# Separate scratch columns for the abs-max reductions in the FFN weight preparation of a transformer-layer kernel

A Trainium2 kernel in raw Bass, reviewed for correctness before it was run.

## The reference

~~~python
import numpy as np
import jax
import jax.numpy as jnp
def _softmax(x, axis=-1):
    return jax.nn.softmax(x, axis=axis)
def _gelu(x):
    return jax.nn.gelu(x, approximate=True)
def _silu(x):
    return jax.nn.silu(x)
def _sigmoid(x):
    return jax.nn.sigmoid(x)
def _layernorm(x, axis=-1, eps=1e-05):
    m = jnp.mean(x, axis=axis, keepdims=True)
    v = jnp.var(x, axis=axis, keepdims=True)
    return (x - m) / jnp.sqrt(v + eps)
def _scatter_add(tgt, idx, src, axis=0):
    return tgt.at[idx].add(src)
def _segment_sum(src, seg, n):
    return jax.ops.segment_sum(src, seg, n)
kernel_name = 'mk_sandwich_d1_jaxref_r4_3d54b5'
def setup_inputs(seed: int=0):
    np.random.seed(seed)
    _w = jnp.asarray
    def _L0_attn_setup():
        import jax, jax.numpy as jnp
        import numpy as np
        D_M = 256
        D_K = 256
        D_V = 256
        key = jax.random.key(seed)
        k1, k2, k3 = jax.random.split(key, 3)
        t = jax.random.normal(k1, (4, 512, D_M), dtype=jnp.float32)
        W_qkv = jax.random.normal(k2, (2 * D_K + D_V, D_M), dtype=jnp.float32) * (1.0 / np.sqrt(D_M))
        b_qkv = jax.random.normal(k3, (2 * D_K + D_V,), dtype=jnp.float32) * 0.01
        return {'t': t, 'W_qkv': W_qkv, 'b_qkv': b_qkv}
    _L0_attn_in = _L0_attn_setup()
    def _L0_ffn_setup():
        import jax, jax.numpy as jnp
        import numpy as np
        DIM = 256
        HIDDEN = 768
        SCALE = 1.0 / 127.0
        def _dequant(w_int, dtype):
            return w_int.astype(dtype) * jnp.asarray(SCALE, dtype)
        key = jax.random.key(seed)
        k_x, k_g, k_u, k_d = jax.random.split(key, 4)
        x = jax.random.normal(k_x, (4, 512, DIM), dtype=jnp.float32)
        w_gate = jax.random.randint(k_g, (HIDDEN, DIM), -127, 128, dtype=jnp.int32)
        w_up = jax.random.randint(k_u, (HIDDEN, DIM), -127, 128, dtype=jnp.int32)
        w_down = jax.random.randint(k_d, (DIM, HIDDEN), -127, 128, dtype=jnp.int32)
        return {'x': x, 'w_gate': w_gate, 'w_up': w_up, 'w_down': w_down}
    _L0_ffn_in = _L0_ffn_setup()
    _d = {'L0_attn_t': _L0_attn_in['t'], 'L0_attn_W_qkv': _L0_attn_in['W_qkv'], 'L0_attn_b_qkv': _L0_attn_in['b_qkv'], 'L0_ffn_w_gate': _L0_ffn_in['w_gate'], 'L0_ffn_w_up': _L0_ffn_in['w_up'], 'L0_ffn_w_down': _L0_ffn_in['w_down']}
    _x0 = _d['L0_attn_t']
    _d['L0_attn_t'] = jax.random.normal(jax.random.fold_in(jax.random.key(seed), 1), (16, 1024, 256), dtype=_x0.dtype)
    del _x0
    return _d
def reference(L0_attn_t, L0_attn_W_qkv, L0_attn_b_qkv, L0_ffn_w_gate, L0_ffn_w_up, L0_ffn_w_down):
    def _L0_attn_ref(t, W_qkv, b_qkv):
        import jax, jax.numpy as jnp
        import numpy as np
        D_M = 256
        D_K = 256
        D_V = 256
        qkv = jnp.einsum('bnd,ed->bne', t, W_qkv) + b_qkv
        Q = qkv[:, :, :D_K]
        K = qkv[:, :, D_K:2 * D_K]
        V = qkv[:, :, 2 * D_K:]
        scores = jnp.einsum('bqd,bkd->bqk', Q, K) / jnp.sqrt(jnp.float32(D_K)).astype(Q.dtype)
        attn = jax.nn.softmax(scores, axis=-1)
        return jnp.einsum('bqk,bkv->bqv', attn, V)
    def _L0_ffn_ref(x, w_gate, w_up, w_down):
        import jax, jax.numpy as jnp
        import numpy as np
        DIM = 256
        HIDDEN = 768
        SCALE = 1.0 / 127.0
        def _dequant(w_int, dtype):
            return w_int.astype(dtype) * jnp.asarray(SCALE, dtype)
        wg = _dequant(w_gate, x.dtype)
        wu = _dequant(w_up, x.dtype)
        wd = _dequant(w_down, x.dtype)
        gate = jnp.einsum('bsd,hd->bsh', x, wg)
        up = jnp.einsum('bsd,hd->bsh', x, wu)
        h = jax.nn.silu(gate) * up
        return jnp.einsum('bsh,dh->bsd', h, wd)
    x = L0_attn_t
    x = x + _layernorm(_L0_attn_ref(_layernorm(x, axis=-1), L0_attn_W_qkv, L0_attn_b_qkv), axis=-1)
    x = x + _layernorm(_L0_ffn_ref(_layernorm(x, axis=-1), L0_ffn_w_gate, L0_ffn_w_up, L0_ffn_w_down), axis=-1)
    return x
_drawn_inputs = setup_inputs
def setup_inputs(seed=0):
    import zlib
    import numpy as np
    out = dict(_drawn_inputs(seed))
    spreads = {}
    factors = {}
    for name, (base, spread) in spreads.items():
        noise = np.random.default_rng([zlib.crc32(name.encode()), seed]).standard_normal(out[name].shape)
        drawn = base * np.exp(spread * noise) if base else spread * noise
        out[name] = jnp.asarray(drawn.astype(out[name].dtype))
    for name, factor in factors.items():
        out[name] = (out[name] * factor).astype(out[name].dtype)
    return out
~~~

## The kernel before

This version failed with a data race:

~~~text
RaceCondition: Single-core race (core 0)
WRITE(am) without proper synchronization with prior op READ(am) which is DVE instruction #84, but this WRITE is only synchronized with DVE instructions through #83.
Prior Instruction I-5141 : DVE TensorTensor wait:S[v_w]>=27 out=[dt.float32@am_set+2:[[6, 128], [1, 1]]] in=[dt.float32@am_set+2:[[6, 128], [1, 1]], dt.float32@am_set+5:[[6, 128], [1, 1]]] op=AluOpType.max  update:S[v_w]++1
Current Instruction I-5143 : DVE TensorReduce out=[dt.float32@am_set+5:[[6, 128], [1, 1]]] in=[dt.float32@hf_set:[[1536, 128], [256, 2], [1, 256]]] op=AluOpType.max axis=AxisListType.XY apply_absolute_value=True  update:S[v_w]++1
~~~

~~~python
import concourse.bass as bass
from concourse import mybir
from contextlib import ExitStack
import math
B, N, D, F = 16, 1024, 256, 768
NT = N // 128
NC = F // 128
EPS = 1e-5
SCALE = 1.0 / 127.0
XS = 2.0 ** 11
LNP = 15.0 * math.log(2.0)
OS = 2.0 ** -25
ZS = 2.0 ** -20
class Queues:
    def __init__(self):
        self.ops = {e: [] for e in ("pe", "act", "dve", "pool", "sp")}
        self.count = {}
    def put(self, engine, fn, waits=(), sig=None, step=1):
        got = None
        if sig is not None:
            self.count[sig] = self.count.get(sig, 0) + step
            got = (sig, self.count[sig])
        self.ops[engine].append((fn, [w for w in waits if w is not None], sig, step))
        return got
    def play(self, engine, handle, sems, part, seen, *args):
        for fn, waits, sig, step in part:
            for name, value in waits:
                if seen.get(name, 0) < value:
                    handle.wait_ge(sems[name], value)
                    seen[name] = value
            inst = fn(handle, *args)
            if sig is not None:
                inst.then_inc(sems[sig], step)
def sandwich(nc, x_d, wqkv_d, b_d, wg_d, wu_d, wd_d, out_d):
    f32 = mybir.dt.float32
    f16 = mybir.dt.float16
    i32 = mybir.dt.int32
    ALU = mybir.AluOpType
    ACT = mybir.ActivationFunctionType
    AX = mybir.AxisListType
    ctx = ExitStack()
    with ctx:
        def sb(name, shape, dt=f32):
            return ctx.enter_context(nc.sbuf_tensor(name, shape, dt))
        def pb(name, shape):
            return ctx.enter_context(nc.psum_tensor(name, shape, f32))
        X = [sb(f"X{i}", [128, NT, D]) for i in range(2)]
        xh, xl = sb("xh", [128, NT, D], f16), sb("xl", [128, NT, D], f16)
        xTh, xTl = sb("xTh", [128, 2, N], f16), sb("xTl", [128, 2, N], f16)
        zTh, zTl = sb("zTh", [128, 2, N], f16), sb("zTl", [128, 2, N], f16)
        P = sb("P", [128, 3, N])
        PTh, PTl = sb("PTh", [128, NT, 512], f16), sb("PTl", [128, NT, 512], f16)
        oTh, oTl = sb("oTh", [128, 2, 512], f16), sb("oTl", [128, 2, 512], f16)
        yTh, yTl = sb("yTh", [128, 2, 512], f16), sb("yTl", [128, 2, 512], f16)
        xn = sb("xn", [128, NT, D])
        yt = sb("yt", [128, 4, D])
        yn = sb("yn", [128, 4, D])
        hf = sb("hf", [128, 3, 512])
        gs = sb("gs", [128, NC, D])
        ft = sb("ft", [128, 4, D])
        Ah, Al = sb("Ah", [128, 2, D], f16), sb("Al", [128, 2, D], f16)
        Vh, Vl = sb("Vh", [128, 2, D], f16), sb("Vl", [128, 2, D], f16)
        Gh, Gl = sb("Gh", [128, 2, F], f16), sb("Gl", [128, 2, F], f16)
        Uh, Ul = sb("Uh", [128, 2, F], f16), sb("Ul", [128, 2, F], f16)
        Wh, Wl = sb("Wh", [128, NC, D], f16), sb("Wl", [128, NC, D], f16)
        cb = sb("cb", [128, 2])
        bq = sb("bq", [128, 2])
        b1 = sb("b1", [1, 3 * D])
        bvb = sb("bvb", [128, D])
        one1 = sb("one1", [1, 128])
        ones = sb("ones", [128, 1])
        mhalf = sb("mhalf", [128, NT])
        ident = sb("ident", [128, 128])
        fl = sb("fl", [128, 8])
        flag = sb("flag", [1, 1], i32)
        am = sb("am", [128, 6])
        ax = sb("ax", [1, 6])
        pw = sb("pw", [1, 16])
        sc1 = sb("sc1", [128, 6])
        sc2 = sb("sc2", [128, 6])
        zw = sb("zw", [128, 2, 512])
        mxs = sb("mxs", [128, 4])
        st1, mv1, rs1 = sb("st1", [128, NT, 6]), sb("mv1", [128, NT, 2]), sb("rs1", [128, NT])
        st2, mv2, rs2 = sb("st2", [128, 4, 6]), sb("mv2", [128, 4, 2]), sb("rs2", [128, 4])
        st3, mv3, rs3 = sb("st3", [128, 4, 6]), sb("mv3", [128, 4, 2]), sb("rs3", [128, 4])
        st4, mv4, rs4 = sb("st4", [128, 4, 6]), sb("mv4", [128, 4, 2]), sb("rs4", [128, 4])
        nmx = sb("nmx", [128, 4])
        rsum = sb("rsum", [128, 8])
        rinv = sb("rinv", [128, 8])
        SB = [pb("S0", [128, 1024]), pb("S1", [128, 1024])]
        TB = [pb("T0", [128, 512]), pb("T1", [128, 512])]
        OB = [pb("O0", [128, 512]), pb("O1", [128, 512])]
        q = Queues()
        put = q.put
        sfree = [(), ()]
        tfree = [(), ()]
        ofree = [(), ()]
        tturn = [0]
        def tbank():
            i = tturn[0] % 2
            tturn[0] += 1
            return i
        def split(src, hi, lo, ready, after=(), scale=None):
            if scale is None:
                h = put("act", lambda e: e.activation(hi, src, ACT.Copy), [ready, *after], "a_hi")
                l = put("dve", lambda e: e.tensor_tensor(out=lo, in0=src, in1=hi, op=ALU.subtract),
                        [ready, h, *after], "v_lo")
            else:
                h = put("act", lambda e: e.activation(hi, src, ACT.Copy, scale=scale), [ready, *after], "a_hi")
                l = put("dve", lambda e: e.scalar_tensor_tensor(out=lo, in0=src, scalar=scale, in1=hi,
                                                               op0=ALU.mult, op1=ALU.subtract),
                        [ready, h, *after], "v_lo")
            return h, l
        def mm3(pe, out, pairs, start=True, stop=True):
            terms = []
            for sh, sl, mh, ml in pairs:
                terms += [(sh, mh), (sh, ml), (sl, mh)]
            for i, (s, m) in enumerate(terms):
                last = pe.matmul(out, s, m, start=(start and i == 0), stop=(stop and i == len(terms) - 1))
            return last
        wq_s = X[1][:, 0:6, :]
        stage = [gs[:, 0:4, :], gs[:, 4:6, :], ft[:, :, :], hf[:, 0, :].rearrange("p (c d) -> p c d", d=D)]
        d_t = [yt[:, 0:3, :].rearrange("p a b -> p (a b)"), yn[:, 0:3, :].rearrange("p a b -> p (a b)")]
        l_w = put("act", lambda e: e.dma_start(wq_s, wqkv_d.rearrange("(c p) d -> p c d", p=128)), (), "d_wqkv", 16)
        l_b = put("act", lambda e: e.dma_start(b1[:, :], b_d.rearrange("(a n) -> a n", a=1)), (), "d_bias", 16)
        loads = {}
        def load_x(b, after=()):
            loads[b] = put("sp", lambda e: e.dma_start(X[b % 2][:, :, :], x_d[b, :, :].rearrange("(p t) d -> p t d", t=NT)),
                           after, f"d_x{b % 2}", 16)
        halves = [put("sp", lambda e, h=h: e.dma_start(
            X[0][:, 4 * h:4 * h + 4, :], x_d[0, :, :].rearrange("(p t) d -> p t d", t=NT)[:, 4 * h:4 * h + 4, :]), (), f"d_x0{'ab'[h]}", 16)
            for h in range(2)]
        for w, (dram, name) in enumerate(((wg_d, "d_g"), (wu_d, "d_u"))):
            for n, (c0, c1) in enumerate(((0, 4), (4, 6))):
                l = put("sp", lambda e, w=w, n=n, c0=c0, c1=c1, dram=dram: e.dma_start(
                    stage[2 * w + n].bitcast(i32), dram[c0 * 128:c1 * 128, :].rearrange("(c p) d -> p c d", p=128)), (), name, 16)
            if w == 0:
                l_g = l
        l_u = l
        for i in range(2):
            l_d = put("sp", lambda e, i=i: e.dma_start(d_t[i].bitcast(i32), wd_d[i * 128:(i + 1) * 128, :]), (), "d_d", 16)
        c_id = put("pool", lambda e: e.memset(ident[:, :], 0.0), (), "p_const")
        c_id = put("pool", lambda e: e.affine_select(out=ident[:, :], in_=ident[:, :], compare_op=ALU.not_equal,
                                                     fill=1.0, base=0, pattern=[[-1, 128]], channel_multiplier=1),
                   [c_id], "p_const")
        c_on = put("pool", lambda e: e.memset(ones[:, :], 1.0), (), "p_const")
        c_on = put("pool", lambda e: e.memset(one1[:, :], 1.0), (), "p_const")
        c_on = put("pool", lambda e: e.memset(mhalf[:, :], -0.5), (), "p_const")
        last = {}
        def norm_stats(srcs, st, mv, ts, waits, after):
            got = [put("dve", lambda e, s=s, t=t: e.bn_stats(st[:, t, :], s), w, "v_st") for s, t, w in zip(srcs, ts, waits)]
            for t, a, w in zip(ts, got, after):
                m = put("dve", lambda e, t=t: e.bn_aggr(mv[:, t, :], st[:, t, :]), [a, w], "v_mv")
            return m
        def inv_std(rs, mv, eps, waits, sig, mul=None):
            a = put("pool", lambda e: e.tensor_scalar(rs, mv, scalar1=eps, scalar2=mul, op0=ALU.add,
                                                      **({} if mul is None else {"op1": ALU.mult})), waits, sig)
            return put("pool", lambda e: e.tensor_tensor(out=rs, in0=rs, in1=mhalf[:, 0:rs.shape[1]], op=ALU.pow),
                       [a, c_on], sig)
        def stats1(b, parts=((0, NT),)):
            X_ = X[b % 2]
            for t0, t1 in parts:
                ready = halves[t0 // 4] if b == 0 else loads[b]
                m = norm_stats([X_[:, t, :] for t in range(t0, t1)], st1, mv1, range(t0, t1), [[ready]] * NT,
                               [last.get(f"xn{t}") for t in range(t0, t1)])
                r = inv_std(rs1[:, t0:t1], mv1[:, t0:t1, 1], EPS, [m], "p_rs1", XS ** -2)
                for t in range(t0, t1):
                    last[f"rs1_{t}"] = r
        def xnorm(b):
            X_ = X[b % 2]
            for t in range(NT):
                last[f"xn{t}"] = put("dve", lambda e, t=t: e.tensor_scalar(
                    xn[:, t, :], X_[:, t, :], scalar1=mv1[:, t, 0:1], scalar2=rs1[:, t:t + 1],
                    op0=ALU.subtract, op1=ALU.mult), [last[f"rs1_{t}"], last.get(f"xl{t}"), last.get("xT_pe")], "v_xn")
            last["xnorm_of"] = {**last.get("xnorm_of", {}), b: last[f"xn{NT - 1}"]}
        stats1(0, ((0, 4), (4, 8)))
        xnorm(0)
        pa = SB[0].rearrange("p (a n) -> p a n", a=2)[:, :, 0:D]
        for di in range(2):
            m_A = put("pe", lambda e, di=di, **_: [
                e.matmul(pa[:, di, :], wq_s[:, c, di * 128:(di + 1) * 128], wq_s[:, 2 + c, :],
                         start=(c == 0), stop=(c == 1)) for c in range(2)][-1], [l_w], "t_w")
        pb_, pc_ = OB[0], OB[1]
        for c in range(2):
            m = put("pe", lambda e, c=c, **_: e.matmul(pb_[:, c:c + 1], b1[0:1, c * 128:(c + 1) * 128], one1[0:1, 0:1],
                                                  start=True, stop=True), [l_b, c_on], "t_w")
        v0 = put("dve", lambda e: e.tensor_copy(bq[:, :], pb_[:, 0:2]), [m], "v_w")
        for dj in range(2):
            m = put("pe", lambda e, dj=dj, **_: [
                e.matmul(pc_[:, dj:dj + 1], wq_s[:, 2 + c, dj * 128:(dj + 1) * 128], bq[:, c:c + 1],
                         start=(c == 0), stop=(c == 1)) for c in range(2)][-1], [l_w, v0], "t_w")
        m_b = put("pe", lambda e, **_: e.matmul(pc_[:, 256:512], one1[0:1, :], b1[0:1, 2 * D:3 * D], start=True, stop=True),
                [c_on], "t_w")
        def abs_max(n, src, waits, factor=1.0):
            m = put("dve", lambda e: e.tensor_reduce(am[:, n:n + 1], src, axis=AX.XY if len(src.shape) == 3 else AX.X,
                                                     op=ALU.max, apply_absolute_value=True), waits, "v_w")
            if factor != 1.0:
                m = put("dve", lambda e: e.tensor_scalar(am[:, n:n + 1], am[:, n:n + 1], scalar1=factor, scalar2=None,
                                                         op0=ALU.mult), [m], "v_w")
            return m
        def powers(c0, c1, bank, free, ready, floor):
            n = c1 - c0
            m = put("pe", lambda e, **_: [e.matmul(bank[0:1, (c - c0) * 128:(c - c0 + 1) * 128], am[:, c:c + 1], ident[:, :],
                                                   start=True, stop=True) for c in range(c0, c1)][-1],
                    [ready, c_id, *free], "t_w")
            v = put("dve", lambda e: e.tensor_reduce(
                ax[0:1, c0:c1], bank[0:1, 0:n * 128].rearrange("p (a n) -> p a n", n=128), axis=AX.X, op=ALU.max), [m], "v_w")
            v = put("dve", lambda e: e.tensor_scalar(ax[0:1, c0:c1], ax[0:1, c0:c1], scalar1=floor, scalar2=None,
                                                     op0=ALU.max), [v], "v_w")
            up, down_ = pw[0:1, 2 * c0:2 * c0 + n], pw[0:1, 2 * c0 + n:2 * c0 + 2 * n]
            v = put("dve", lambda e: e.tensor_scalar(up.bitcast(i32), ax[0:1, c0:c1].bitcast(i32),
                                                     scalar1=0x7F800000, scalar2=None, op0=ALU.bitwise_and), [v], "v_w")
            v = put("dve", lambda e: e.reciprocal(down_, up), [v], "v_w")
            m = put("pe", lambda e, **_: e.matmul(bank[:, 384:384 + 2 * n], one1[0:1, :], pw[0:1, 2 * c0:2 * c0 + 2 * n],
                                                  start=True, stop=True), [v, c_on], "t_w")
            return m, [bank[:, 384 + i:385 + i] for i in range(2 * n)]
        def scaled(dst, src, k, waits):
            return put("dve", lambda e: e.tensor_scalar(dst, src, scalar1=k, scalar2=None, op0=ALU.mult), waits, "v_w")
        abs_max(1, wq_s[:, 4:6, :], [l_w])
        x0 = abs_max(0, pa, [m_A])
        x1 = abs_max(5, pc_[:, 0:2], [m_b], 2.0 ** -10)
        x1 = put("dve", lambda e: e.tensor_tensor(out=am[:, 0:1], in0=am[:, 0:1], in1=am[:, 5:6], op=ALU.max), [x0, x1], "v_w")
        m, (pA, pV, iA, iV) = powers(0, 2, pb_, (v0,), x1, 2.0 ** -100)
        sA, sC, sS, sV, eps2, iV_ = (sc1[:, n:n + 1] for n in range(6))
        for dst, src, k in ((sA, iA, 2.0 ** 14), (sC, iA, 2.0 ** 5), (sS, pA, 2.0 ** -20), (sV, iV, 2.0 ** 14),
                            (iV_, iV, 1.0), (eps2, iV, EPS ** 0.5)):
            s1_ok = scaled(dst, src, k, [m])
        s2_ok = put("dve", lambda e: e.tensor_tensor(out=eps2, in0=eps2, in1=eps2, op=ALU.mult), [s1_ok], "v_w")
        A_ok = sfree[0] = split(pa, Ah[:, :, :], Al[:, :, :], s1_ok, scale=sA)
        bias_ok = scaled(cb[:, :], pc_[:, 0:2], sC, [s1_ok])
        v2 = scaled(bvb[:, :], pc_[:, 256:512], iV_, [s1_ok])
        ofree[0], ofree[1] = (s1_ok,), (v2,)
        def transposed(blocks, out_h, out_l, ready, after=(), bank=None, scale=None):
            if bank is None:
                k = tbank()
                ps, free = TB[k], tfree[k]
            else:
                k, ps, free = None, *bank
            n = len(blocks)
            m = put("pe", lambda e, **_: [
                e.transpose(ps[:, j * 128:(j + 1) * 128], blk, ident[:, :]) for j, blk in enumerate(blocks)][-1],
                    [*ready, *free], "t_tr")
            src = ps[:, 0:n * 128]
            if len(out_h.shape) == 3:
                src = src.rearrange("p (a b) -> p a b", a=out_h.shape[1])
            h, l = split(src, out_h, out_l, m, after, scale)
            if bank is None:
                tfree[k] = (h, l)
            return m, (h, l)
        V_ok = []
        def value_weights():
            for di in range(2):
                _, ok = transposed([wq_s[:, 4 + c, di * 128:(di + 1) * 128] for c in range(2)],
                                   Vh[:, di, :], Vl[:, di, :], [l_w, c_id, s1_ok], scale=sV)
            V_ok.extend(ok)
        def xsplit(b, ts):
            for t in ts:
                h = put("act", lambda e, t=t: e.activation(xh[:, t, :], xn[:, t, :], ACT.Copy),
                        [last[f"xn{t}"], last.get("PV")], "a_xh")
                last[f"xl{t}"] = put("pool", lambda e, t=t: e.tensor_tensor(
                    out=xl[:, t, :], in0=xn[:, t, :], in1=xh[:, t, :], op=ALU.subtract), [h, last.get("PV")], "p_xl")
            last["xhat"] = last[f"xl{ts[-1]}"]
        def xtrans(b, t, bank=None):
            last["xT_pe"], last[f"xT{t // 4}"] = transposed(
                [xn[:, t + j, d * 128:(d + 1) * 128] for d in range(2) for j in range(2)],
                xTh[:, :, t * 128:(t + 2) * 128], xTl[:, :, t * 128:(t + 2) * 128],
                [last[f"xn{t + 1}"], c_id], [last.get("S")], bank)
        def zproj(b, g):
            for dj in range(2):
                k = tbank()
                m = put("pe", lambda e, k=k, dj=dj, **_: mm3(e, TB[k][:, :], [
                    (Ah[:, di, dj * 128:(dj + 1) * 128], Al[:, di, dj * 128:(dj + 1) * 128],
                     xTh[:, di, g * 512:(g + 1) * 512], xTl[:, di, g * 512:(g + 1) * 512]) for di in range(2)]),
                        [*A_ok, *last[f"xT{g}"], *tfree[k]], "t_z")
                hi, lo = zTh[:, dj, g * 512:(g + 1) * 512], zTl[:, dj, g * 512:(g + 1) * 512]
                h = put("act", lambda e, k=k, dj=dj, hi=hi: e.activation(hi, TB[k][:, :], ACT.Identity, bias=cb[:, dj:dj + 1],
                                                                        scale=ZS), [m, bias_ok, last.get("S")], "a_hi")
                w = put("dve", lambda e, k=k, dj=dj: e.tensor_scalar(zw[:, dj, :], TB[k][:, :], scalar1=ZS, scalar2=cb[:, dj:dj + 1],
                                                                   op0=ALU.mult, op1=ALU.add), [m, h, bias_ok, last.get(f"zw{dj}")], "v_zw")
                l = put("pool", lambda e, dj=dj, hi=hi, lo=lo: e.tensor_tensor(out=lo, in0=zw[:, dj, :], in1=hi, op=ALU.subtract),
                        [w, h, last.get("S")], "p_zl")
                last[f"zw{dj}"] = l
                tfree[k] = (h, w)
            last[f"z{g}"] = (h, l)
        def scores(b, g, t):
            i = (4 * g + t)
            k, col = i % 2, i * 128
            m = None
            for half in range(2):
                m = put("pe", lambda e, half=half, **_: mm3(e, SB[k][:, half * 512:(half + 1) * 512], [
                    (zTh[:, dj, col:col + 128], zTl[:, dj, col:col + 128],
                     xTh[:, dj, half * 512:(half + 1) * 512], xTl[:, dj, half * 512:(half + 1) * 512]) for dj in range(2)]),
                        [*last[f"z{g}"], *last[f"xT{half}"], *sfree[k]], "t_S")
            last["S"] = m
            c = i % 4
            x = put("dve", lambda e: e.tensor_reduce(mxs[:, c:c + 1], SB[k][:, :], axis=AX.X, op=ALU.max, negate=True),
                    [m], "v_max")
            x = put("dve", lambda e: e.tensor_scalar(nmx[:, c:c + 1], mxs[:, c:c + 1], scalar1=sS, scalar2=LNP,
                                                     op0=ALU.mult, op1=ALU.add), [x, last.get(f"exp{c}")], "v_max")
            last[f"max{i}"] = x
            last[f"Sm{i}"] = m
        def expo(b, g, t):
            i = 4 * g + t
            k, c, pbuf = i % 2, i % 4, i % 3
            e_ = put("act", lambda e: e.activation(P[:, pbuf, :], SB[k][:, :], ACT.Exp, bias=nmx[:, c:c + 1], scale=sS,
                                                  accum_out=rsum[:, i:i + 1]),
                     [last[f"max{i}"], last.get(f"PT{pbuf}"), last.get("wprep"), last.get(f"rinv{g}")], "a_exp")
            sfree[k] = (e_,)
            last[f"exp{c}"] = e_
            last[f"e{i}"] = e_
        def ptrans(b, g, t):
            i = 4 * g + t
            pbuf = i % 3
            for half in range(2):
                m, ok = transposed([P[:, pbuf, (4 * half + j) * 128:(4 * half + j + 1) * 128] for j in range(4)],
                                   PTh[:, 4 * half:4 * half + 4, t * 128:(t + 1) * 128],
                                   PTl[:, 4 * half:4 * half + 4, t * 128:(t + 1) * 128],
                                   [last[f"e{i}"]], [last.get("PV"), last.get("DN")])
                last[f"PTok{half}"] = ok
            last[f"PT{pbuf}"] = m
        def pv(b, g, between=None):
            last[f"rinv{g}"] = put("dve", lambda e: e.reciprocal(rinv[:, 4 * g:4 * g + 4], rsum[:, 4 * g:4 * g + 4]),
                                   [last[f"e{4 * g + 3}"], last.get(f"Y{g}")], "v_rinv")
            for dh in range(2):
                for q0 in range(0, NT, 4):
                    if between:
                        between(2 * dh + q0 // 4)
                    m = put("pe", lambda e, dh=dh, q0=q0, **_: mm3(e, OB[dh][:, :], [
                        (xh[:, kt, dh * 128:(dh + 1) * 128], xl[:, kt, dh * 128:(dh + 1) * 128],
                         PTh[:, kt, :], PTl[:, kt, :]) for kt in range(q0, q0 + 4)], q0 == 0, q0 == 4),
                            [*last[f"PTok{q0 // 4}"], last["xhat"], *ofree[dh]], "t_PV")
                last[f"PVm{dh}"] = m
            last["PV"] = m
        def pv_out(b, g, dhs=(0, 1)):
            for dh in dhs:
                h, l = split(OB[dh][:, :], oTh[:, dh, :], oTl[:, dh, :], last[f"PVm{dh}"], [last.get("Yp")], OS)
                ofree[dh] = (h, l)
                last["oT"] = (h, l)
        def ymm(b, g, ts, banks, between=None):
            todo = []
            for t0 in ts[::2]:
                pair = []
                for t in (t0, t0 + 1):
                    if t == 3 and between:
                        between()
                    out, free, setfree = banks(t)
                    m = put("pe", lambda e, t=t, out=out, **_: mm3(e, out, [
                        (oTh[:, dh, t * 128:(t + 1) * 128], oTl[:, dh, t * 128:(t + 1) * 128],
                         Vh[:, dh, :], Vl[:, dh, :]) for dh in range(2)]),
                            [*last["oT"], *V_ok, *free], "t_Y")
                    pair.append((t, out))
                last["Yp"] = m
                todo.append((m, pair, setfree))
            last["Ytodo"] = todo
        def after_y(b, g):
            X_ = X[b % 2]
            for m, pair, setfree in last["Ytodo"]:
                ys = []
                for t, out in pair:
                    i = 4 * g + t
                    ys.append(put("dve", lambda e, t=t, i=i, out=out: e.scalar_tensor_tensor(
                        out=yt[:, t, :], in0=out, scalar=rinv[:, i:i + 1], in1=bvb[:, :], op0=ALU.mult, op1=ALU.add),
                            [m, last[f"rinv{g}"], last.get(f"yadd{t}"), last.get("wprep"), bias_ok], "v_y"))
                last[f"Y{g}"] = ys[-1]
                setfree(ys[-1])
                ts = [t for t, _ in pair]
                mv = norm_stats([yt[:, t, :] for t in ts], st2, mv2, ts, [[y] for y in ys], [last.get(f"yadd{t}") for t in ts])
                yield
            r = inv_std(rs2[:, :], mv2[:, :, 1], eps2, [mv, s2_ok], "p_rs2")
            yield
            for t in range(4):
                i = 4 * g + t
                n = put("dve", lambda e, t=t: e.tensor_scalar(
                    yt[:, t, :], yt[:, t, :], scalar1=mv2[:, t, 0:1], scalar2=rs2[:, t:t + 1],
                    op0=ALU.subtract, op1=ALU.mult), [r], "v_yn")
                last[f"yadd{t}"] = put("pool", lambda e, t=t, i=i: e.tensor_tensor(
                    out=X_[:, i, :], in0=X_[:, i, :], in1=yt[:, t, :], op=ALU.add),
                    [n, last["xnorm_of"][b]], "p_x2")
                if t == 1:
                    yield
            yield
            for t0 in (0, 2):
                ts = (t0, t0 + 1)
                mv = norm_stats([X_[:, 4 * g + t, :] for t in ts], st3, mv3, ts, [[last[f"yadd{t}"]] for t in ts],
                                [last.get(f"yn{t}") for t in ts])
                yield
            r = inv_std(rs3[:, :], mv3[:, :, 1], EPS, [mv], "p_rs3", XS ** -2)
            yield
            for t in range(4):
                i = 4 * g + t
                last[f"yn{t}"] = put("dve", lambda e, t=t, i=i: e.tensor_scalar(
                    yn[:, t, :], X_[:, i, :], scalar1=mv3[:, t, 0:1], scalar2=rs3[:, t:t + 1],
                    op0=ALU.subtract, op1=ALU.mult), [r, last.get(f"ynT{t}")], "v_yn2")
                if t == 1:
                    yield
        def ytrans(b, g, banks=(None, None)):
            for t in (1, 3):
                m, ok = transposed(
                    [yn[:, t - 1, 0:128], yn[:, t, 0:128], yn[:, t - 1, 128:256], yn[:, t, 128:256]],
                    yTh[:, :, (t - 1) * 128:(t + 1) * 128], yTl[:, :, (t - 1) * 128:(t + 1) * 128],
                    [last[f"yn{t}"]], [last.get("GU")], banks[t // 2])
                last[f"ynT{t}"] = last[f"ynT{t - 1}"] = m
            last["yT"] = ok
        def passes(e, out, terms, start=True, stop=True):
            for i, (s_, m_) in enumerate(terms):
                last_ = e.matmul(out, s_, m_, start=(start and i == 0), stop=(stop and i == len(terms) - 1))
            return last_
        def gate_up(b, g, c):
            k, r = c % 2, c % 3
            for n, (wh, wl) in enumerate(((Gh, Gl), (Uh, Ul))):
                cs = slice(c * 128, (c + 1) * 128)
                m = put("pe", lambda e, three, n=n, wh=wh, wl=wl: passes(
                    e, SB[k][:, n * 512:(n + 1) * 512],
                    [(wh[:, di, cs], yTh[:, di, :]) for di in range(2)] +
                    [(wl[:, di, cs], yTh[:, di, :]) for di in range(2) if three], stop=False),
                        [last["yT"][0], *sfree[k]], "t_GU")
                m = put("pe", lambda e, three, n=n, wh=wh: passes(
                    e, SB[k][:, n * 512:(n + 1) * 512], [(wh[:, di, cs], yTl[:, di, :]) for di in range(2)], start=False),
                        [last["yT"][1]], "t_GU")
                if n == 0:
                    s = put("act", lambda e: e.activation(hf[:, r, :], SB[k][:, 0:512], ACT.Silu, scale=sc2[:, 3:4]),
                            [m, last["sc2"], last.get("wprep"), last.get(f"hl{r}"), last.get(f"hh{r}")], "a_silu")
            last["GU"] = m
            p = put("dve", lambda e: e.scalar_tensor_tensor(out=hf[:, r, :], in0=SB[k][:, 512:1024], scalar=sc2[:, 4:5],
                                                            in1=hf[:, r, :], op0=ALU.mult, op1=ALU.mult), [m, s], "v_h")
            sfree[k] = (s, p)
            last[f"p{c}"] = p
            for d in ([c - 1] if c else []) + ([c] if c == NC - 1 else []):
                hsplit(g, d)
        def hsplit(g, c):
            r, p = c % 3, last[f"p{c}"]
            hh = put("act", lambda e: e.activation(PTh[:, c, :], hf[:, r, :], ACT.Copy),
                     [p, last["PV"], last.get("DN")], "a_hh")
            eng = "dve" if c >= NC - 2 - (g == 0) else "pool"
            hl = put(eng, lambda e: e.tensor_tensor(out=PTl[:, c, :], in0=hf[:, r, :], in1=PTh[:, c, :], op=ALU.subtract),
                     [p, hh, last["PV"], last.get("DN")], "v_hl" if eng == "dve" else "p_hl")
            last[f"hh{r}"], last[f"hl{r}"] = hh, hl
            last[f"hT{c}"] = (hh, hl)
        def down(b, g, between=None, at_once=False):
            X_ = X[b % 2]
            done, outs = [], {}
            for t in range(4):
                if t == 3 and between:
                    between()
                k = t // 2
                out = OB[k][:, (t % 2) * 256:(t % 2) * 256 + 256]
                for c0, c1 in (((0, NC - 3), (NC - 3, NC - 2), (NC - 2, NC - 1), (NC - 1, NC)) if t == 0 else ((0, NC),)):
                    ts_ = slice(t * 128, (t + 1) * 128)
                    m = put("pe", lambda e, three, out=out, c0=c0, c1=c1, ts_=ts_: passes(
                        e, out, [(h_[:, c, ts_], w_[:, c, :]) for c in range(c0, c1)
                                 for h_, w_ in ((PTh, Wh), (PTl, Wh), *(((PTh, Wl),) if three else ()))],
                        c0 == 0, c1 == NC),
                            [*last[f"hT{c1 - 1}"], *ofree[k]], "t_DN")
                last["DN"] = m
                outs[t] = out
                if t % 2 == 0:
                    continue
                ts = (t - 1, t)
                mv = norm_stats([outs[u] for u in ts], st4, mv4, ts, [[m]] * 2, [last.get(f"fn{u}") for u in ts])
                r = inv_std(rs4[:, t - 1:t + 1], mv4[:, t - 1:t + 1, 1], sc2[:, 5:6], [mv, last["sc2"], last.get(f"fn{t}")], "p_rs4")
                done += [(m, r, outs[u]) for u in ts]
                if at_once:
                    down_end(b, g, done, ts)
            last["down"] = (b, g, done)
        def down_end(b, g, done, ts=range(4)):
            X_ = X[b % 2]
            final = len(ts) == 2
            for t in ts:
                i, k = 4 * g + t, t // 2
                m, r, out = done[t]
                n = put("dve", lambda e, t=t, out=out: e.tensor_scalar(
                    ft[:, t, :], out, scalar1=mv4[:, t, 0:1], scalar2=rs4[:, t:t + 1],
                    op0=ALU.subtract, op1=ALU.mult), [m, r, last.get(f"fadd{t}")], "v_f")
                last[f"fn{t}"] = n
                a = put("dve" if final else "pool", lambda e, t=t, i=i: e.tensor_tensor(
                    out=X_[:, i, :], in0=X_[:, i, :], in1=ft[:, t, :], op=ALU.add), [n], "v_out" if final else "p_out")
                last[f"fadd{t}"] = a
                if t % 2 == 1:
                    ofree[k] = (n,)
            i0, i1 = 4 * g + ts[0], 4 * g + ts[-1] + 1
            o = put("sp", lambda e: e.dma_start(out_d[b, :, :].rearrange("(p t) d -> p t d", t=NT)[:, i0:i1, :],
                                               X_[:, i0:i1, :]), [a], f"d_out{b % 2}", 16)
            last[f"out{b % 2}"] = o
        def t_banks():
            pair = {}
            def banks(t):
                if t % 2 == 0:
                    pair["k"] = tbank()
                    free = tfree[pair["k"]]
                else:
                    free = ()
                k = pair["k"]
                def setfree(y):
                    tfree[k] = (y,)
                return TB[k][:, (t % 2) * 256:(t % 2) * 256 + 256], free, setfree
            return banks
        def s_half(k, j):
            return SB[k][:, j * 512:(j + 1) * 512], sfree[k]
        def s_used(k, readers):
            sfree[k] = (*sfree[k], *readers)
        def s_banks(k):
            first, ys = sfree[k], []
            def banks(t):
                def setfree(y):
                    ys.append(y)
                    sfree[k] = tuple(ys)
                return SB[k][:, t * 256:(t + 1) * 256], first, setfree
            return banks
        for t in range(0, NT, 2):
            xtrans(0, t)
        zproj(0, 0)
        zproj(0, 1)
        def ffn_weights():
            cv = []
            for n in range(4):
                cv.append(put("dve", lambda e, n=n: e.tensor_copy(stage[n], stage[n].bitcast(i32)), [(l_g, l_u)[n // 2]], "v_w"))
            for i in range(2):
                cd = put("dve", lambda e, i=i: e.tensor_copy(d_t[i], d_t[i].bitcast(i32)), [l_d], "v_w")
            yield
            for n in range(2):
                abs_max(2 + n, stage[2 * n], [cv[2 * n]])
                v = abs_max(5, stage[2 * n + 1], [cv[2 * n + 1]])
                v = put("dve", lambda e, n=n: e.tensor_tensor(out=am[:, 2 + n:3 + n], in0=am[:, 2 + n:3 + n], in1=am[:, 5:6],
                                                              op=ALU.max), [v], "v_w")
            abs_max(4, d_t[0], [cd])
            v = abs_max(5, d_t[1], [cd])
            v = put("dve", lambda e: e.tensor_tensor(out=am[:, 4:5], in0=am[:, 4:5], in1=am[:, 5:6], op=ALU.max), [v], "v_w")
            k = tbank()
            m, (pG, _, _, iG, iU, iD) = powers(2, 5, TB[k], tfree[k], v, 1.0)
            sW = [sc2[:, n:n + 1] for n in range(3)]
            for dst, src, f_ in ((sW[0], iG, 2.0 ** 6), (sW[1], iU, 2.0 ** 6), (sW[2], iD, 2.0 ** 6),
                                 (sc2[:, 3:4], pG, SCALE * 2.0 ** -17), (sc2[:, 4:5], iG, 2.0 ** -13),
                                 (sc2[:, 5:6], iG, 2.0 ** 10 * EPS ** 0.5 / (SCALE * SCALE))):
                w_s = scaled(dst, src, f_, [m])
            tfree[k] = (w_s,)
            for n, f_ in enumerate((2.0 ** -6, 2.0 ** -6)):
                v = put("dve", lambda e, n=n, f_=f_: e.scalar_tensor_tensor(
                    out=sc2[:, 5:6], in0=sc2[:, 5:6], scalar=f_, in1=sW[n + 1], op0=ALU.mult, op1=ALU.mult), [w_s], "v_w")
            last["sc2"] = put("dve", lambda e: e.tensor_tensor(out=sc2[:, 5:6], in0=sc2[:, 5:6], in1=sc2[:, 5:6], op=ALU.mult),
                              [v], "v_w")
            yield
            for w, (h_, l_) in enumerate(((Gh, Gl), (Uh, Ul))):
                for c0, c1 in ((0, 4), (4, 6)):
                    src = stage[2 * w + c0 // 4]
                    for di in range(2):
                        m, w_ok = transposed([src[:, c - c0, di * 128:(di + 1) * 128] for c in range(c0, c1)],
                                             h_[:, di, c0 * 128:c1 * 128], l_[:, di, c0 * 128:c1 * 128],
                                             [cv[2 * w + c0 // 4], w_s, c_id], scale=sW[w])
                        yield
            for c0 in range(0, NC, 2):
                m, w_ok = transposed([d_t[j % 2][:, (c0 + j // 2) * 128:(c0 + j // 2 + 1) * 128] for j in range(4)],
                                     Wh[:, c0:c0 + 2, :], Wl[:, c0:c0 + 2, :], [cd, w_s, c_id], scale=sW[2])
                yield
            last["wprep"] = m
            for n, w in enumerate((Gl, Ul, Wl)):
                r = put("dve", lambda e, n=n, w=w: e.tensor_reduce(fl[:, n:n + 1], w[:, :, :], axis=AX.XY, op=ALU.max,
                                                                   apply_absolute_value=True), [*w_ok], "v_w")
            r = put("dve", lambda e: e.tensor_reduce(fl[:, 3:4], fl[:, 0:3], axis=AX.X, op=ALU.max), [r], "v_w")
            r = put("dve", lambda e: e.tensor_scalar(fl[:, 4:5], fl[:, 3:4], scalar1=0.0, scalar2=None, op0=ALU.not_equal), [r], "v_w")
            last["fl"] = r
        def ffn_flag():
            k = tbank()
            m = put("pe", lambda e, k=k, **_: e.matmul(TB[k][0:1, 0:1], fl[:, 4:5], ones[:, 0:1], start=True, stop=True),
                    [last["fl"], c_on, *tfree[k]], "t_w")
            last["flag"] = put("dve", lambda e, k=k: e.tensor_copy(flag[0:1, 0:1], TB[k][0:1, 0:1]), [m], "v_w")
            tfree[k] = (last["flag"],)
        prep = ffn_weights()
        def step(side, n=1):
            for _ in range(n):
                next(side, None)
        for b in range(B):
            more = b + 1 < B
            scores(b, 0, 0)
            if b:
                down(b - 1, 1)
            expo(b, 0, 0)
            xsplit(b, (0, 1))
            if b == 0:
                value_weights()
                load_x(1, V_ok)
            for t in (1, 2, 3):
                scores(b, 0, t)
                ptrans(b, 0, t - 1)
                expo(b, 0, t)
                if t == 1 and b:
                    down_end(*last["down"])
                    if more:
                        load_x(b + 1, [last[f"out{(b + 1) % 2}"]])
                xsplit(b, (2 * t, 2 * t + 1))
            scores(b, 1, 0)
            ptrans(b, 0, 3)
            expo(b, 1, 0)
            scores(b, 1, 1)
            expo(b, 1, 1)
            if b:
                pv(b, 0)
            else:
                pv(b, 0, between=lambda n: step(prep, (1, 3, 3, 3)[n]))
                step(prep, 99)
            if more:
                stats1(b + 1)
                xnorm(b + 1)
            pv_out(b, 0)
            if b == 0:
                ffn_flag()
                n_prologue = len(q.ops["pe"])
            ptrans(b, 1, 0)
            scores(b, 1, 2)
            ptrans(b, 1, 1)
            expo(b, 1, 2)
            scores(b, 1, 3)
            ptrans(b, 1, 2)
            expo(b, 1, 3)
            ymm(b, 0, range(4), s_banks(0), between=lambda: ptrans(b, 1, 3))
            side = after_y(b, 0)
            if more:
                xtrans(b + 1, 0, s_half(1, 0))
                xtrans(b + 1, 2, s_half(1, 1))
                s_used(1, last["xT0"])
            step(side, 4)
            def read_first(n):
                if n == 2:
                    pv_out(b, 1, (0,))
                    step(side, 4)
            pv(b, 1, between=read_first)
            pv_out(b, 1, (1,))
            step(side, 99)
            if more:
                zproj(b + 1, 0)
            ytrans(b, 0, (s_half(0, 0), s_half(0, 1)))
            s_used(0, last["yT"])
            if more:
                xtrans(b + 1, 4, s_half(1, 0))
                xtrans(b + 1, 6, s_half(1, 1))
                s_used(1, last["xT1"])
            ymm(b, 1, range(4), t_banks())
            side = after_y(b, 1)
            step(side)
            for c, n in enumerate((1, 1, 1, 1, 1, 0)):
                gate_up(b, 0, c)
                step(side, n)
            step(side, 2)
            if more:
                zproj(b + 1, 1)
            step(side, 99)
            down(b, 0, between=lambda: ytrans(b, 1))
            for c in range(NC):
                gate_up(b, 1, c)
                if c == 0:
                    down_end(*last["down"])
        down(B - 1, 1, at_once=True)
        sems = {n: ctx.enter_context(nc.semaphore(n)) for n in q.count}
        block = ctx.enter_context(nc.Block())
        @block.sync
        def _(e):
            q.play("sp", e, sems, q.ops["sp"], {})
            for s in ("d_out0", "d_out1"):
                e.wait_ge(sems[s], q.count[s])
        @block.gpsimd
        def _(e):
            q.play("pool", e, sems, q.ops["pool"], {})
        @block.scalar
        def _(e):
            q.play("act", e, sems, q.ops["act"], {})
        @block.vector
        def _(e):
            q.play("dve", e, sems, q.ops["dve"], {})
        @block.tensor
        def _(e):
            def run(part, seen, three):
                for fn, waits, sig, step in part:
                    for name, value in waits:
                        if seen.get(name, 0) < value:
                            e.wait_ge(sems[name], value)
                            seen[name] = value
                    inst = fn(e, three=three)
                    if sig is not None:
                        inst.then_inc(sems[sig], step)
            seen = {}
            run(q.ops["pe"][:n_prologue], seen, None)
            e.wait_ge(sems[last["flag"][0]], last["flag"][1])
            wide = e.value_load(flag[0:1, 0:1], min_val=0, max_val=128)
            with e.If(wide == 0):
                run(q.ops["pe"][n_prologue:], dict(seen), False)
            with e.Else():
                run(q.ops["pe"][n_prologue:], dict(seen), True)
_INS = ["L0_attn_t", "L0_attn_W_qkv", "L0_attn_b_qkv", "L0_ffn_w_gate", "L0_ffn_w_up", "L0_ffn_w_down"]
def kernel(**inputs):
    import numpy as _np
    import concourse.bacc as _bacc
    from concourse import mybir as _mybir
    from concourse.bass_utils import run_bass_kernel_spmd as _run
    nc = _bacc.Bacc("TRN2", target_bir_lowering=False, num_devices=1)
    arrays, args = {}, []
    for name in _INS:
        a = _np.ascontiguousarray(inputs[name])
        arrays[f"in_{name}"] = a
        args.append(nc.dram_tensor(f"in_{name}", a.shape, _mybir.dt.from_np(a.dtype), kind="ExternalInput").ap())
    out = nc.dram_tensor("out_x", (B, N, D), _mybir.dt.float32, kind="ExternalOutput").ap()
    sandwich(nc, *args, out)
    r = _run(nc, [arrays], core_ids=[0])
    return r.results[0]["out_x"]
~~~

## The change

The kernel runs an attention and FFN sandwich layer on hand-written per-engine queues with explicit semaphores, splitting operands into fp16 high and low parts. During the first batch, `ffn_weights` converts the integer weights, finds the largest magnitude of each matrix and derives power-of-two scales from it. The change widens `am` from six to nine columns and gives each second partial maximum its own column (6, 7 and 8) instead of reusing column 5. No partial maximum is then overwritten while an earlier combine may still be reading it.

~~~diff
--- before.py
+++ after.py
@@ -72,9 +72,9 @@
         mhalf = sb("mhalf", [128, NT])
         ident = sb("ident", [128, 128])
         fl = sb("fl", [128, 8])
         flag = sb("flag", [1, 1], i32)
-        am = sb("am", [128, 6])
+        am = sb("am", [128, 9])
         ax = sb("ax", [1, 6])
         pw = sb("pw", [1, 16])
         sc1 = sb("sc1", [128, 6])
         sc2 = sb("sc2", [128, 6])
@@ -518,14 +518,14 @@
                 cd = put("dve", lambda e, i=i: e.tensor_copy(d_t[i], d_t[i].bitcast(i32)), [l_d], "v_w")
             yield
             for n in range(2):
                 abs_max(2 + n, stage[2 * n], [cv[2 * n]])
-                v = abs_max(5, stage[2 * n + 1], [cv[2 * n + 1]])
-                v = put("dve", lambda e, n=n: e.tensor_tensor(out=am[:, 2 + n:3 + n], in0=am[:, 2 + n:3 + n], in1=am[:, 5:6],
+                v = abs_max(6 + n, stage[2 * n + 1], [cv[2 * n + 1]])
+                v = put("dve", lambda e, n=n: e.tensor_tensor(out=am[:, 2 + n:3 + n], in0=am[:, 2 + n:3 + n], in1=am[:, 6 + n:7 + n],
                                                               op=ALU.max), [v], "v_w")
             abs_max(4, d_t[0], [cd])
-            v = abs_max(5, d_t[1], [cd])
-            v = put("dve", lambda e: e.tensor_tensor(out=am[:, 4:5], in0=am[:, 4:5], in1=am[:, 5:6], op=ALU.max), [v], "v_w")
+            v = abs_max(8, d_t[1], [cd])
+            v = put("dve", lambda e: e.tensor_tensor(out=am[:, 4:5], in0=am[:, 4:5], in1=am[:, 8:9], op=ALU.max), [v], "v_w")
             k = tbank()
             m, (pG, _, _, iG, iU, iD) = powers(2, 5, TB[k], tfree[k], v, 1.0)
             sW = [sc2[:, n:n + 1] for n in range(3)]
             for dst, src, f_ in ((sW[0], iG, 2.0 ** 6), (sW[1], iU, 2.0 ** 6), (sW[2], iD, 2.0 ** 6),
~~~

## The check

The check is the build for the chip, then a run in the instruction-level simulator with its race detector on. The run must end, and the outputs must be finite and agree with the reference within bounds. The ways it can end:

A. it passes
B. a data race: two accesses to the same memory (SBUF, PSUM or DRAM) that nothing orders, a PSUM bank conflict among them
C. a semaphore race: a wait that different increments can meet, or an increment or clear that is not ordered with a wait and can change what the wait sees
D. deadlock or hang: instructions wait on each other for ever, whether the build finds the cycle, the simulator stops, or the run times out
E. NaN or inf turns up in an output or on the way
F. wrong values: finite, but they differ from the reference by more than the check allows
G. a read of memory that was never written or still holds another tile's data, or an access out of bounds
H. the build refuses the kernel: no space, an operand or instruction that the hardware rules do not allow, or a check of the builder such as low-precision accumulation
I. the chip stops the program with an error

## The review, before the run

**What the detector demands.** The earlier report flagged two DVE instructions on the same engine. Queue order therefore does not count, and a later DVE instruction that conflicts with the earlier one needs a wait on a semaphore that covers the earlier one, or an explicit drain between them. The report also let an unsynchronised write to `am` column 3 pass, so overlap is judged by the bytes touched. Every same-engine reuse near the edit needs this test.

**Counting `v_w`.** Only DVE increments it.
- `v0` is 1, the attention scale preparation ends at 19, and the weight conversions are 20 to 25.
- `abs_max(2)` is 26, the second partial is 27, and the combine is 28. The combine waits for 27, which matches the report's `S[v_w]>=27`.
- After the change, `abs_max(3)` is 29, `abs_max(7)` is 30, and the combine is 31, waiting for 30.
- `abs_max(4)` is 32, `abs_max(8)` is 33, and the combine is 34, waiting for 33.

**`am`: safe.** Columns 6, 7 and 8 are each written once and read once, behind the wait `[v]`. That wait also covers the first partial, which has a lower count. Column 5 is now used only in the attention preparation, ordered by `[x0, x1]`. PE reads columns 2 to 4 behind `ready`, which is 34. Nothing rewrites them.

**`powers(2, 5, ...)`: safe.** It uses `ax` columns 2 to 4 and `pw` columns 4 to 9, disjoint from the first call. The four DVE steps, 35 to 38, form a chain: the first waits for the PE matmul and each later one waits on its predecessor. The bank uses columns 0 to 383 and then 384 to 389, which fits in 512. The second matmul waits for the reciprocal.

**Scales: safe.** Six `scaled` calls, 39 to 44, write distinct `sc2` columns from PSUM. `w_s` is 44.

**The eps product in `sc2[:, 5:6]`: least trusted.** The loop is `for n, f_ in enumerate((2.0 ** -6, 2.0 ** -6))`. Each trip issues a `scalar_tensor_tensor` with `out=sc2[:, 5:6], in0=sc2[:, 5:6]`, and each waits on `[w_s]`.
- Trip 0 is count 45. It waits for 44, which covers all six scales.
- Trip 1 is count 46. It reads the column that 45 just wrote and writes it again, but its only wait is 44.
- `play` emits nothing for trip 1, because `seen["v_w"]` is already 44. No instruction between them gives another ordering.
- Trip 0 assigns `v`, but trip 1 does not use it. Only the following square waits on `[v]`, which is 46.

This is an unsynchronised read after write, and write after write, on adjacent DVE instructions. It is stronger than the write after read already flagged. The Trainium skill page "VectorE: DVE Perf Modes" says the drain between DVE instructions does not make a same-engine read after write safe. The old failure came earlier in the DVE queue, at count 30, so this pair was not reached.

**Other points checked.**
- `stage` and `d_t` conversions: the waits on `cv` and `cd` cover the reductions.
- `fl` reductions: `w_ok` carries the last `v_lo` and `a_hi` counts, which cover `Gl`, `Ul` and `Wl`.
- `eps2` square in the attention path: it waits for `s1_ok`, the last scale written.
- Statistics: `bn_aggr` waits for its own `bn_stats`.
- Space: the large tensors come to roughly 140 KiB per partition, so three more floats fit.
- Shapes: `am[:, 8:9]` is in bounds for width 9.
- Semaphore totals: the edit adds and removes no increments, so no new hang appears.
- Numerics: the maxima and scales have the same values as before.

Chances: A 4%, B 92%, C 1%, D 1%, E 0.5%, F 0.5%, G 0.3%, H 0.5%, I 0.2%.

Forecast: B

## The result

The version failed with a data race.

~~~text
RaceCondition: Single-core race (core 0)
READ(sc2) without proper synchronization with prior op WRITE(sc2) which is DVE instruction #101, but this READ is only synchronized with DVE instructions through #100.
Prior Instruction I-5166 : DVE TensorScalarPtr wait:S[v_w]>=44 out=[dt.float32@sc2_set+5:[[6, 128], [1, 1]]] in=[dt.float32@sc2_set+5:[[6, 128], [1, 1]], 0.015625, dt.float32@sc2_set+1:[[6, 128], [1, 1]]] op0=AluOpType.mult reverse0=False op1=AluOpType.mult reverse1=False apply_transpose=False is_tensor_scalar_addr=False is_scalar_tensor_tensor=True is_tensor_tensor_scan=False negate_second_output=False  update:S[v_w]++1
Current Instruction I-5167 : DVE TensorScalarPtr out=[dt.float32@sc2_set+5:[[6, 128], [1, 1]]] in=[dt.float32@sc2_set+5:[[6, 128], [1, 1]], 0.015625, dt.float32@sc2_set+2:[[6, 128], [1, 1]]] op0=AluOpType.mult reverse0=False op1=AluOpType.mult reverse1=False apply_transpose=False is_tensor_scalar_addr=False is_scalar_tensor_tensor=True is_tensor_tensor_scan=False negate_second_output=False  update:S[v_w]++1
~~~

## The repair

A later version passed the same check. Against the failing version:

~~~diff
--- before.py
+++ after.py
@@ -533,9 +533,10 @@
                                  (sc2[:, 5:6], iG, 2.0 ** 10 * EPS ** 0.5 / (SCALE * SCALE))):
                 w_s = scaled(dst, src, f_, [m])
             tfree[k] = (w_s,)
+            v = w_s
             for n, f_ in enumerate((2.0 ** -6, 2.0 ** -6)):
                 v = put("dve", lambda e, n=n, f_=f_: e.scalar_tensor_tensor(
-                    out=sc2[:, 5:6], in0=sc2[:, 5:6], scalar=f_, in1=sW[n + 1], op0=ALU.mult, op1=ALU.mult), [w_s], "v_w")
+                    out=sc2[:, 5:6], in0=sc2[:, 5:6], scalar=f_, in1=sW[n + 1], op0=ALU.mult, op1=ALU.mult), [v], "v_w")
             last["sc2"] = put("dve", lambda e: e.tensor_tensor(out=sc2[:, 5:6], in0=sc2[:, 5:6], in1=sc2[:, 5:6], op=ALU.mult),
                               [v], "v_w")
             yield
~~~

## Why

The fault lies in a loop of `ffn_weights` that the change does not touch:

`for n, f_ in enumerate((2.0 ** -6, 2.0 ** -6)):`

Each trip issues a `scalar_tensor_tensor` with `out=sc2[:, 5:6], in0=sc2[:, 5:6]`, and each passes the wait list `[w_s]`. The two trips form a chain, because the second multiplies the column that the first has just written. Each trip assigns its completion to `v`, but the next trip does not wait on it.

Only DVE signals `v_w`, and the counts run as follows:
- The attention preparation ends at 19 and the six conversions take 20 to 25.
- The three groups of maxima take 26 to 34, and the four DVE steps in `powers` take 35 to 38.
- The six `scaled` calls take 39 to 44, so `w_s` is 44.
- Trip 0 is 45 and waits for 44. Trip 1 is 46 and also asks only for 44.

`play` skips a wait that the engine has already made: `if seen.get(name, 0) < value:`. After trip 0, `seen["v_w"]` is 44, so trip 1 is emitted with no wait at all.

The message shows both trips. The prior instruction carries `wait:S[v_w]>=44` and reads `sc2_set+1`, which is `sW[1]`, so it is trip 0. The current one has no wait and reads `sc2_set+2`, so it is trip 1. Both name `sc2_set+5` as input and output. The detector does not take DVE queue order as ordering. It finds trip 1 covered through DVE instruction #100, while the write it reads is #101.

The numbering agrees with the earlier report. There the combine was #84, and it is `v_w` 28 by the count above. Seventeen instructions later gives #101 and `v_w` 45.

The loop was already in the kernel before the change. That run stopped at the write to `am` column 5, which is `v_w` 30, so it never reached count 46. Giving columns 6, 7 and 8 to the second partials did remove the old race. It neither caused nor could remove this one.

The repair has two working lines. The wait list becomes `[v]`, so trip 1 waits for trip 0's count of 45. The line `v = w_s` before the loop keeps trip 0 waiting for 44. Without it, `v` would still be the last combine, count 34, which DVE has already passed. Trip 0 would then read `sc2[:, 5:6]` with nothing ordering it after the scale writes; that variant is not run.

The repair is a cure. The added wait is satisfied only when the first product has completed. The squaring after the loop already waited on `[v]`, which is 46, and is unchanged.

The repaired version passed the same check and these lines are its only difference, so no other race or wrong value was left for this check to find. The failing run does not show whether its output values would have been right, because the detector stopped it.

## On a chip

It could leave a wrong number: the Trainium skill page "VectorE: DVE Perf Modes" reports stale reads on trn2 between consecutive DVE instructions that have no semaphore between them, and says the drain does not make this safe. Here trip 1 could read `sc2[:, 5:6]` without the first factor, which would give the final layer norm a wrong epsilon. With a largest up weight of 127 the missing factor is 2^-6, so epsilon would come out 2^12 times too large, about 0.04 in the reference's units; no run shows whether the outputs would move noticeably. This exact pair of instructions was not run on a chip.

## The review in hindsight

The review was right and named the exact pair. The deciding step was counting `v_w` through to 45 and 46 and then applying the rule in `play`: "`play` emits nothing for trip 1, because `seen["v_w"]` is already 44." That turned a wait list which looks present in the source into an instruction with no wait, as the tool printed it.

Two earlier steps made this possible. The review took from the first report that same-engine queue order does not count as ordering. It also noticed that the first failure came at count 30, so later code had not yet been tested, and it carried on past the edited lines. Its closing of the edited `am` columns as safe agrees with the run, which went past them.

## What to carry to other kernels

When a race detector stops at its first finding, a repair of that one place says nothing about later code. Search the rest of the function for the same pattern before trusting the fix.

In hand-written queues, look at every loop that updates one buffer in place. A trip that reads or rewrites bytes written by the trip before it must be ordered after that trip, here by waiting on its signal; a wait on a value fixed before the loop does not order one trip after another. Where a helper drops waits already satisfied, count the semaphore to see which waits are really emitted, also between two instructions of one engine.
